# A change to a kernel

A Trainium2 kernel in raw Bass. Each change is traced through the code before it is run; then its result is given, and at the end why.

## The inputs

From the reference program:

~~~python
kernel_name = 'mk_flamingo_gated_d2_seqx_r2_5f6f96'
~~~

The reference program's inputs, by name, type and shape:

~~~text
x: float32 [8, 512, 512]
ctx_1024: float32 [8, 512, 512]
g_xattn: float32 [2]
g_ffn: float32 [2]
L0_xattn_Wq: float32 [512, 512]
L0_xattn_bq: float32 [512]
L0_xattn_Wk: float32 [512, 512]
L0_xattn_bk: float32 [512]
L0_xattn_Wv: float32 [512, 512]
L0_xattn_bv: float32 [512]
L0_xattn_Wo: float32 [512, 512]
L0_xattn_bo: float32 [512]
L0_ffn_w_gate: float32 [1536, 512]
L0_ffn_w_up: float32 [1536, 512]
L0_ffn_w_down: float32 [512, 1536]
L1_xattn_Wq: float32 [512, 512]
L1_xattn_bq: float32 [512]
L1_xattn_Wk: float32 [512, 512]
L1_xattn_bk: float32 [512]
L1_xattn_Wv: float32 [512, 512]
L1_xattn_bv: float32 [512]
L1_xattn_Wo: float32 [512, 512]
L1_xattn_bo: float32 [512]
L1_ffn_router_w: float32 [512, 8]
L1_ffn_router_b: float32 [8]
L1_ffn_w1: float32 [8, 512, 1024]
L1_ffn_b1: float32 [8, 1024]
L1_ffn_w2: float32 [8, 1024, 512]
L1_ffn_b2: float32 [8, 512]
~~~

## The kernel

This version passes the check below. Parts that the changes do not touch are left out, as marked.

~~~python
from contextlib import ExitStack
import numpy as np
import concourse.bass as bass
from concourse import mybir
F32 = mybir.dt.float32
F32R = mybir.dt.float32r
BF16 = mybir.dt.bfloat16
I16 = mybir.dt.int16
U16 = mybir.dt.uint16
I32 = mybir.dt.int32
U32 = mybir.dt.uint32
ALU = mybir.AluOpType
ACT = mybir.ActivationFunctionType
AX = mybir.AxisListType
P = 128
B, S, D = 8, 512, 512
T = B * S
NT = T // P
DT = D // P
ST = S // P
H, HD = 16, 32
HG = P // HD
G = H // HG
# ... lines 24 to 33 left out
    def sem(name):
        made.append(nc.alloc_semaphore(tag + name))
        return made[-1]
    return sem
def f32(ap):
# ... lines 39 to 44 stand in the diff
    keys_of = [(max(0, q - span), q + 1) if masked else (0, ST) for q in range(ST)]
    queries_of = [(k, min(ST, k + span + 1)) if masked else (0, ST) for k in range(ST)]
    NY = B * G
    PW = (span + 1) * P if masked else S
    with ExitStack() as ctx:
        def sb(name, shape, dt=F32):
            return ctx.enter_context(nc.sbuf_tensor(tag + name, shape, dt))
        def ps(name, shape, dt=F32):
            return ctx.enter_context(nc.psum_tensor(tag + name, shape, dt))
        sem = stage_semaphores(nc, ctx, tag)
        w_hi = sb("w_hi", [P, 3, DT, D], F32R)
        w_lo = sb("w_lo", [P, 3, DT, D], F32R)
        wo = sb("wo", [P, DT, D])
        bo_row = sb("bo_row", [P, D])
        ctx_raw = sb("ctx_raw", [P, DT, S])
        ctx_hi = sb("ctx_hi", [P, DT, S], F32R)
        ctx_lo = sb("ctx_lo", [P, DT, S], F32R)
        x_tile = sb("x_tile", [P, ST, D])
        ht_hi = sb("ht_hi", [P, DT, S], F32R)
        ht_lo = sb("ht_lo", [P, DT, S], F32R)
        qk_hi = sb("qk_hi", [P, 2, 2, S], F32R)
        qk_lo = sb("qk_lo", [P, 2, 2, S], F32R)
        NR = 3 * HD + 1
        q_stack = sb("q_stack", [P, 2, HG, S], F32R)
        k_stack = sb("k_stack", [P, 2, HG, S], F32R)
        v_sb = sb("v_sb", [P, ST, D])
        probs = sb("probs", [P, 2, HG, PW])
        negmax = sb("negmax", [P, HG, ST])
        negmax_t = sb("negmax_t", [HG * ST, P], F32R)
        sums = sb("sums", [P, S])
# ... lines 75 to 98 stand in the diff
            mask_row = sb("mask_row", [P, PW], BF16)
            cos_t = sb("cos_t", [P, S])
            sin_t = sb("sin_t", [P, S])
            swap = sb("swap", [P, 2, S])
# ... lines 103 to 107 left out
        psm = ps("psm", [P, 512])
# ... lines 109 to 143 left out
        s_nm_p = sem("s_nm_p")
        s_nm_t = sem("s_nm_t")
        s_st = sem("s_st")
# ... lines 147 to 152 stand in the diff
        s_o = sem("s_o")
        s_o_out = sem("s_o_out")
        s_res = [sem("s_res0"), sem("s_res1")]
# ... lines 156 to 158 left out
        s_ve_o = sem("s_ve_o")
        s_rstd_o = sem("s_rstd_o")
        s_nmr_o = sem("s_nmr_o")
# ... lines 162 to 168 stand in the diff
        MU = 2 if masked else 1
        STACK = 16 * 2 * 3 * HG
        NCONST = 16 * (7 + 3 * masked)
        M_STEPS = [range(0, 3), range(3, 6), range(6, 8), range(0)]
# ... lines 173 to 179 stand in the diff
        def fillers(b, g, k):
            y, ahead, behind = b * G + g, b + 1 < B, b > 0
            if k == 0:
                return [("qk", 2 * (y + 2) + Q), ("qk", 2 * (y + 2) + K)] if y + 2 < NY else []
            if (g, k) == (0, 1):
                return [("v", b * ST + 3)]
            if g == 1 and k in (1, 2):
                return [("t", (b + 1) * ST + 2 * k - 2), ("t", (b + 1) * ST + 2 * k - 1)] if ahead else []
            if (g, k) in O_STEPS:
                return [("o", (b - 1) * ST + O_STEPS.index((g, k)))] if behind else []
            if g == 3 and k:
                return [("v", (b + 1) * ST + k - 1)] if ahead else []
            return []
        order = [("t", t) for t in range(ST)] + [("qk", n) for n in range(4)] + [("v", t) for t in range(3)]
        for y in range(NY):
            for k in range(ST):
                order += fillers(y // G, y % G, k)
# ... lines 197 to 205 left out
        def _(sp):
            def rows_of(a, o):
                return a[o // ST, o % ST * P:(o % ST + 1) * P, :]
            def to_stack(y):
                for kind, dst, parts in ((Q, q_stack, (qk_hi, qk_hi, qk_lo)), (K, k_stack, (qk_hi, qk_lo, qk_hi))):
                    sp.wait_ge(s_lo, 2 * y + kind + 1)
                    for part, src in enumerate(parts):
                        for j in range(HG):
                            sp.dma_start(f32(dst[HD * part:HD * part + HD, y % 2, j, :]),
                                         f32(src[HD * j:HD * j + HD, y % 2, kind, :])).then_inc(s_stack[y % 2], 16)
            def maximum_rows(y):
                sp.wait_ge(s_nm_t, y + 1)
                row = f32(q_stack[3 * HD:NR, y % 2, :, :]).rearrange("r j (t q) -> r (j t) q", t=ST)
# ... lines 219 to 227 left out
            def load_residual(o):
# ... lines 229 to 232 left out
                    sp.wait_ge(s_bvo, 1)
                sp.dma_start(x_new[:, o % 2, :], rows_of(x_in, o)).then_inc(s_res[o % 2], 16)
            def store(o):
# ... lines 236 to 242 stand in the diff
                if m == 1:
                    load_ctx(0)
            loads = [(ident[:], consts["ident"]), (b_col[Q][:], cols["bq"]), (b_col[K][:], cols["bk"]),
                     (bv_col[:], cols["bv"]), (bo_row[:], bo_in), (gate_col[:], gate), (wo[:], w_in[3])]
            if masked:
# ... lines 248 to 254 left out
            for b in range(B):
                for g in range(G):
                    y, o = b * G + g, (b - 1) * ST
                    if b and g != 1:
                        load_residual(o + g)
                    if y + 1 < NY:
                        if y:
                            sp.wait_ge(s_st, y * ST * HG)
# ... lines 263 to 272 left out
                    if y + 1 < NY:
# ... lines 274 to 276 left out
                load_residual((B - 1) * ST + t)
                if t:
                    store((B - 1) * ST + t - 1)
# ... lines 280 to 286 stand in the diff
                sp.wait_ge(s_last, 17)
        @block.scalar
        def _(act):
            def context(b, d):
                act.wait_ge(s_ctx_in, (b + 1) * 16)
                if b and d == 0:
                    act.wait_ge(s_qk, 2 * b * G)
                    act.wait_ge(s_v, b * ST)
                act.activation(ctx_hi[:, d, :], ctx_raw[:, d, :], ACT.Copy).then_inc(s_ctx_hi, 1)
            def transposed(n):
                t = n % ST
                act.wait_ge(s_t, n + 1)
                act.activation(ht_hi[:, :, t * P:(t + 1) * P], bank("t", n).rearrange("p (d t) -> p d t", d=DT),
                               ACT.Copy).then_inc(s_ht_hi, 1)
            def queries_keys(n):
# ... lines 302 to 306 left out
                act.activation(dst, bank("qk", n), ACT.Identity,
                               bias=b_col[kind][:, y % G:y % G + 1]).then_inc(done, 1)
            def turned(n):
                y, kind = n // 2, n % 2
                act.wait_ge(s_rope, n + 1)
                act.activation(qk_hi[:, y % 2, kind, :], f32(qk_lo[:, y % 2, kind, :]), ACT.Copy).then_inc(s_hi, 1)
            def values(n):
                act.wait_ge(s_v, n + 1)
                if n >= ST:
                    act.wait_ge(s_pv, (n // ST * G - 1) * ST + n % ST + 1)
                act.activation(v_sb[:, n % ST, :], bank("v", n), ACT.Copy).then_inc(s_v_out, 1)
            def exponential(y, k, j):
                q0, q1 = queries_of[k]
# ... lines 320 to 325 stand in the diff
            def take_out(y):
                b, g = y // G, y % G
                act.wait_ge(s_pv, (y + 1) * ST)
                if y:
# ... lines 330 to 345 stand in the diff
                act.activation(w_hi[:, m], raw_of[m], ACT.Copy).then_inc(s_w_hi, 1)
            for d in range(DT):
                context(0, d)
# ... lines 349 to 351 left out
            act.activation(w_hi[:, 2], raw_of[2], ACT.Copy).then_inc(s_w_hi, 1)
            act.wait_ge(s_const, NCONST)
            act.activation(tanh_g[:], gate_col[:], ACT.Tanh).then_inc(s_tanh, 1)
# ... lines 355 to 361 left out
            def evacuate(b, g, k):
                y, n = b * G + g, 2 * (b * G + g + 2)
# ... lines 364 to 401 left out
        def _(pool):
# ... lines 403 to 406 left out
            def deviation(n):
                t = n % ST
                pool.wait_ge(s_ve, n + 1)
                pool.tensor_tensor(rstd[:, t:t + 1], ve[:, t:t + 1], halfneg[:], ALU.pow).then_inc(s_rstd, 1)
            def deviation_out(o):
                i = o % 2
                pool.wait_ge(s_ve_o, o + 1)
                pool.tensor_tensor(rstd_o[:, i:i + 1], ve_o[:, i:i + 1], halfneg[:], ALU.pow).then_inc(s_rstd_o, 1)
# ... lines 415 to 420 left out
            def normalise_heads(y, t):
                cut = slice(t * P, (t + 1) * P)
                slot = att_slot(y // G, y % G)
# ... lines 424 to 429 stand in the diff
            pool.wait_ge(s_setup, 2)
            for t in range(ST):
                deviation(t)
# ... lines 433 to 438 left out
                    turn(n)
            pool.wait_ge(s_bo, 2)
            for b in range(B):
# ... lines 442 to 475 stand in the diff
                add_bias((B - 1) * ST + t)
                deviation_out((B - 1) * ST + t)
        @block.vector
        def _(dve):
            def stats(n):
# ... lines 481 to 487 left out
                dve.tensor_scalar(ve[:, t:t + 1], mv[:, t, 1:2], EPS, None, ALU.add).then_inc(s_ve, 1)
            def normalise(n):
                t = n % ST
                dve.wait_ge(s_rstd, n + 1)
                dve.tensor_scalar(x_tile[:, t, :], x_tile[:, t, :], mv[:, t, 0:1], rstd[:, t:t + 1],
                                  ALU.subtract, ALU.mult).then_inc(s_hn, 1)
            def transposed_low(n):
                t = n % ST
                cut = (slice(None), slice(None), slice(t * P, (t + 1) * P))
# ... lines 497 to 499 left out
            def low(n):
# ... lines 501 to 505 left out
                else:
                    dve.scalar_tensor_tensor(dst, bank("qk", n), b_col[kind][:, y % G:y % G + 1], hi,
                                             ALU.add, ALU.subtract).then_inc(s_lo, 1)
# ... lines 509 to 514 left out
            def turn(n):
# ... lines 516 to 519 left out
                dve.tensor_tensor(lin, lin, swap[:, kind, :], ALU.add).then_inc(s_rope, 1)
            def maximum(y, i):
                q, j = i // 2, i % 2 * 2
                k0, k1 = keys_of[q]
                dve.wait_ge(s_pa, y * NM + i + 1)
                if masked:
                    for u in range(2):
                        tile = pa[:, u, k0 * P:k1 * P]
                        dve.tensor_tensor_reduce(tile, tile, mask_row[:, PW - (k1 - k0) * P:PW], 1.0, -3.0e38,
                                                 ALU.add, ALU.max, negmax[:, j + u, q:q + 1]).then_inc(s_max, 1)
                else:
                    dve.tensor_reduce(negmax[:, j:j + 2, q:q + 1], pa[:], AX.X, ALU.max).then_inc(s_max, 1)
            def maxima_to_rows(y):
                dve.wait_ge(s_nm_p, y + 1)
                if y:
                    dve.wait_ge(s_mrow[(y - 1) % 2], ((y - 1) // 2 + 1) * 16)
                dve.tensor_scalar(negmax_t[:], pa[0:HG * ST, 0, 0:P], -1.0, None, ALU.mult).then_inc(s_nm_t, 1)
# ... lines 537 to 543 stand in the diff
                dve.wait_ge(s_xb, o + 1)
                dve.scalar_tensor_tensor(x_new[:, i, :], bank("o", o), tanh_g[:], x_new[:, i, :],
                                         ALU.mult, ALU.add).then_inc(s_o_out, 1)
                dve.wait_ge(s_o_out, o + 1)
                dve.bn_stats(bn_o[:, i, :], x_new[:, i, :]).then_inc(s_bn_o, 1)
# ... lines 549 to 551 left out
                dve.tensor_scalar(ve_o[:, i:i + 1], mv_o[:, i, 1:2], EPS, None, ALU.add).then_inc(s_ve_o, 1)
            def out_scale(o):
                i = o % 2
                dve.wait_ge(s_rstd_o, o + 1)
                dve.scalar_tensor_tensor(nmr_o[:, i:i + 1], mv_o[:, i, 0:1], -1.0, rstd_o[:, i:i + 1],
                                         ALU.mult, ALU.mult).then_inc(s_nmr_o, 1)
# ... lines 558 to 564 stand in the diff
            for t in range(ST):
                stats(t)
            for t in range(ST):
# ... lines 568 to 570 left out
            dve.memset(f32(k_stack[3 * HD:NR]), 1.0).then_inc(s_setup, 1)
# ... lines 572 to 576 left out
            for g in range(G):
                dve.tensor_scalar(x_new[:, 0, g * P:(g + 1) * P], ident[:], 0.0, bv_col[:, g:g + 1],
                                  ALU.mult, ALU.add).then_inc(s_bv, 1)
            if masked:
# ... lines 581 to 596 left out
            for i in range(NM):
                maximum(0, i)
            maxima_to_rows(0)
            dve.wait_ge(s_bvo, 1)
            dve.tensor_tensor(bo_row[:], bo_row[:], po[:], ALU.add).then_inc(s_bo, 1)
            dve.wait_ge(s_bo, 1)
            dve.wait_ge(s_tanh, 1)
            dve.tensor_scalar(bo_row[:], bo_row[:], tanh_g[:], None, ALU.mult).then_inc(s_bo, 1)
            for b in range(B):
                ahead = b + 1 < B
                for g in range(G):
# ... lines 608 to 620 stand in the diff
                    if b and g:
                        out_stats(o + (0, 0, 1, 3)[g])
                    if g == 1 and ahead:
                        normalise((b + 1) * ST)
                        normalise((b + 1) * ST + 1)
                    if more:
                        maximum(y + 1, 3)
                    if later:
                        swap_halves(n + Q) if rope else low(n + Q)
                    if more:
                        maximum(y + 1, 4)
                    if later:
                        swap_halves(n + K) if rope else low(n + K)
                    if more:
                        maximum(y + 1, 5)
                    if g == 1 and ahead:
                        normalise((b + 1) * ST + 2)
# ... lines 638 to 643 stand in the diff
                    if g == 1 and ahead:
                        transposed_low((b + 1) * ST)
# ... lines 646 to 652 stand in the diff
                        out_max(o + 2)
                    if b >= 2 and g == 0:
                        out_max(o - 1)
# ... lines 656 to 663 stand in the diff
                    if rope and later:
                        turn(n + Q)
                        turn(n + K)
                        low(n + Q)
                        low(n + K)
                    if g == 0 and ahead:
# ... lines 670 to 675 left out
            for t in range(ST):
                invert_sums(NY - 1, t)
            out_max(last - 1)
            for o in range(last, NT):
# ... lines 680 to 684 left out
            if hmax_out is not None:
                dve.wait_ge(s_hmax, NT)
                dve.tensor_reduce(hmax_all[:], hmax[:], AX.X, ALU.max).then_inc(s_last, 1)
        @block.tensor
        def _(pe):
            def open_tile(kind, n):
                before = place[kind, n] - 2
                if before >= 0:
                    pe.wait_ge(*taken(*order[before]))
                return bank(kind, n)
            def three_passes(out, lhs, rhs, between):
                for d in range(DT):
                    (lh, ll), (rh, rl) = lhs(d), rhs(d)
                    for n, (l, r) in enumerate(((lh, rh), (lh, rl), (ll, rh))):
                        mm = pe.matmul(out, l, r, start=(d == 0 and n == 0), stop=(d == DT - 1 and n == 2))
# ... lines 700 to 702 left out
            def project_qk(n, between):
# ... lines 704 to 708 left out
                cut = slice(g * P, (g + 1) * P)
                three_passes(open_tile("qk", n), lambda d: (w_hi[:, kind, d, cut], w_lo[:, kind, d, cut]),
                             lambda d: (hi[:, d, :], lo[:, d, :]), between).then_inc(s_qk, 1)
            def project_v(n, between):
                cut = slice(n % ST * P, (n % ST + 1) * P)
                three_passes(open_tile("v", n), lambda d: (ctx_hi[:, d, cut], ctx_lo[:, d, cut]),
                             lambda d: (w_hi[:, 2, d, :], w_lo[:, 2, d, :]), between).then_inc(s_v, 1)
            def transpose(n, between):
                out = open_tile("t", n)
                pe.wait_ge(s_hn, n + 1)
                for d in range(DT):
                    mm = pe.transpose(out[:, d * P:(d + 1) * P], x_tile[:, n % ST, d * P:(d + 1) * P], ident[:])
                mm.then_inc(s_t, 1)
                between()
            def project_out(n, between):
                b, t = n // ST, n % ST
                out = open_tile("o", n)
                pe.wait_ge(s_norm, (b * G + G - 1) * ST + t + 1)
                for g in range(G):
                    mm = pe.matmul(out, att[:, att_slot(b, g), t * P:(t + 1) * P], wo[:, g, :],
# ... lines 729 to 731 left out
                mm.then_inc(s_o, 1)
            def score_max(y, i):
# ... lines 734 to 741 left out
                for u in range(2):
                    j = i % 2 * 2 + u
                    rows = slice(HD * j, HD * j + HD)
                    mm = pe.matmul(pa[:, u, k0 * P:k1 * P], qk_hi[rows, y % 2, Q, q * P:(q + 1) * P],
                                   qk_hi[rows, y % 2, K, k0 * P:k1 * P], start=True, stop=True)
                mm.then_inc(s_pa, 1)
            def transpose_maxima(y):
                pe.wait_ge(s_max, (y + 1) * NM * MU)
                pe.transpose(pa[0:HG * ST, 0, 0:P], negmax[:].rearrange("p j q -> p (j q)"), ident[:]).then_inc(s_nm_p, 1)
            def score(y, k, j):
# ... lines 752 to 756 left out
                if n >= 2:
                    pe.wait_ge(s_exp, n - 1)
                out = pst[:, n % 2, :]
                mm = pe.matmul(out[:, q0 * P:q1 * P], k_stack[0:NR, y % 2, j, k * P:(k + 1) * P],
                               q_stack[0:NR, y % 2, j, q0 * P:q1 * P], start=True, stop=not masked)
                if masked:
                    far = k + span < ST
                    mm = pe.matmul(out[:, k * P:(k + 1) * P], ident_b[:], masks[:, 1, :], start=False, stop=not far)
                    if far:
                        mm = pe.matmul(out[:, (q1 - 1) * P:q1 * P], ident_b[:], masks[:, 0, :],
                                       start=False, stop=True)
                mm.then_inc(s_st, 1)
            def value_products(y, k, with_ones):
                b, g = y // G, y % G
                q0, q1 = queries_of[k]
# ... lines 772 to 778 stand in the diff
                for j in range(HG):
                    h = g * HG + j
                    lhs = ones[:] if with_ones else v_sb[:, k, h * HD:(h + 1) * HD]
# ... lines 782 to 789 stand in the diff
                if t == 0:
                    pe.wait_ge(s_const, NCONST)
                transpose(t, nothing)
# ... lines 793 to 799 left out
            pe.wait_ge(s_bv, G)
            for g in range(G):
                mm = pe.matmul(po[:], x_new[:, 0, g * P:(g + 1) * P], wo[:, g, :], start=(g == 0), stop=(g == G - 1))
            mm.then_inc(s_bvo, 1)
# ... lines 804 to 808 left out
            for b in range(B):
                for g in range(G):
                    y = b * G + g
                    for k in range(ST):
                        maxima = iter(M_STEPS[k] if y + 1 < NY else ())
# ... lines 814 to 817 left out
                        before = (y, k - 1) if k else (y - 1, ST - 1)
# ... lines 819 to 821 left out
                        if k == 3 and y + 1 < NY:
                            transpose_maxima(y + 1)
                        if before[0] >= 0:
                            value_products(*before, False)
# ... lines 826 to 832 stand in the diff
                                project_qk(n, row_maxima)
                            if kind == "v":
                                project_v(n, row_maxima)
                            if kind == "t":
                                transpose(n, row_maxima)
# ... lines 838 to 845 stand in the diff
IT = I // P
QBLOCK = 32
QMAX_A = 2.0 ** 15 - 1.0
# ... lines 849 to 884 left out
def mlp_weights(nc, weights, ident_in, ident, gate_w, up_w, spill):
    with ExitStack() as ctx:
        def sb(name, shape, dt=F32):
            return ctx.enter_context(nc.sbuf_tensor("mw_" + name, shape, dt))
        sem = stage_semaphores(nc, ctx, "mw_")
# ... lines 890 to 899 left out
        pt = ctx.enter_context(nc.psum_tensor("mw_pt", [P, 2, 512], F32))
# ... lines 901 to 922 left out
        def where(b, m, c):
            if m == 2:
                return down_hi[:, c % 2], down_lo[:, c % 2]
            cut = bass.ds(b * (3 * P) + c * P, P)
            return tuple(w[:, :, cut] for w in (gate_w, up_w)[m])
        @block.sync
        def _(sp):
# ... lines 930 to 943 left out
        def _(dve):
# ... lines 945 to 948 left out
            with dve.Fori(0, RB) as b:
# ... lines 950 to 955 left out
                for n, (m, c) in enumerate(units):
# ... lines 957 to 959 left out
                    dve.tensor_reduce(amax[:, u, :], v, AX.X, ALU.max, apply_absolute_value=True).then_inc(s_amax, 1)
# ... lines 961 to 964 left out
                    dve.reciprocal(rstep[:, u, :], step[:, u, :]).then_inc(s_rstep, 1)
# ... lines 966 to 978 left out
        def _(pe):
            pe.wait_ge(s_ident, 16)
            with pe.Fori(0, RB) as b:
                for n in range(NU):
                    pe.wait_ge(s_wq, b * NU + n + 1)
                    pe.wait_ge(s_lo, b * NU + n + 1)
                    for d in range(DT):
                        mm = pe.transpose(pt[:, n % 2, d * P:(d + 1) * P], wq[:, n % 2, d * P:(d + 1) * P], ident[:])
                    mm.then_inc(s_pt, 1)
        @block.scalar
        def _(act):
            with act.Fori(0, RB) as b:
                for n, (m, c) in enumerate(units):
                    if m == 2:
                        before = b * 2 + c // 2 + 1 if c % 2 == 0 else b + 1
                        act.wait_ge(s_down[c % 2], before * 32)
                    passed(act, s_pt, b * NU + n + 1, s_passed_act)
                    hi, _ = where(b, m, c)
                    act.activation(hi, pt[:, n % 2, :].rearrange("p (d o) -> p d o", d=DT), ACT.Copy).then_inc(s_hi, 1)
def sigmoid_u16(dve, sig, out):
    return dve.tensor_scalar(out, sig, SIG_ONE, SIG_ONE - 1.0, ALU.mult, ALU.min)
def mlp_inner(nc, m, h_in, hmax_in, ident, weights, spill, silu_q, scale, inv, peak, peak_all, mix, find_scale):
    with ExitStack() as ctx:
        def sb(name, shape, dt=F32):
            return ctx.enter_context(nc.sbuf_tensor(f"mi{m}_" + name, shape, dt))
        sem = stage_semaphores(nc, ctx, f"mi{m}_")
# ... lines 1005 to 1021 left out
        pt = ctx.enter_context(nc.psum_tensor(f"mi{m}_pt", [P, 2, 512], F32))
        pm = ctx.enter_context(nc.psum_tensor(f"mi{m}_pm", [P, 4, 512], F32))
# ... lines 1024 to 1074 left out
        def _(sp):
# ... lines 1076 to 1096 left out
        def _(act):
            def widen(b, t):
                act.wait_ge(s_pt, b * ST + t + 1)
                act.wait_ge(s_int, b * ST + t + 3)
                act.activation(h_q[:, t % 2, :], h_int[:, t % 2, :], ACT.Copy).then_inc(s_q, 1)
            def hi(b, v, t):
                act.wait_ge(s_pt, b * ST + t + 3)
                act.activation(ht_hi[:, v, :, t * P:(t + 1) * P], pt[:, t % 2, :].rearrange("p (d t) -> p d t", d=DT),
                               ACT.Copy).then_inc(s_hi, 1)
            def silu_to_int(i):
# ... lines 1107 to 1110 left out
                act.activation(cells(b, n), raw[:, n % 2], ACT.Copy, scale=inv["silu"][:]).then_inc(s_silu_int, 1)
            def body(b, v, more, half):
                for n in range(IT):
# ... lines 1114 to 1118 left out
                    act.activation(out[:, n // 2 % 2, n % 2, :], pm[:, n % 4, :], ACT.Copy).then_inc(s_out, 1)
                    if more and n in WIDEN:
                        widen(b + 1, WIDEN.index(n))
                    if m == 1:
                        i = b * IT + n
                        if half == 0 and n % 2 == 0:
                            passed(act, s_raw[0], (b * (IT // 2) + n // 2 + 1) * 16, s_passed_act)
                            act.activation(cells(b, n), raw[:, 0], ACT.Copy, scale=inv["gate"][:]).then_inc(s_gate_int[0], 1)
# ... lines 1127 to 1147 left out
        def _(pool):
# ... lines 1149 to 1159 left out
        def _(dve):
# ... lines 1161 to 1231 left out
        def _(pe):
            def turn(b, t):
                pe.wait_ge(s_q, b * ST + t + 3)
                pe.wait_ge(s_lo, b * ST + t + 1)
                for d in range(DT):
                    mm = pe.transpose(pt[:, t % 2, d * P:(d + 1) * P], h_q[:, t % 2, d * P:(d + 1) * P], ident[:])
                mm.then_inc(s_pt, 1)
            def body(b, v, more, half):
                pe.wait_ge(s_lo, b * ST + ST + 2)
                for n in range(IT):
                    pe.wait_ge(s_out, b * IT + n + 1)
                    cut = slice(n * P, (n + 1) * P)
                    for d in range(DT):
                        ops = ((w_hi, ht_hi), (w_hi, ht_lo), (w_lo, ht_hi))
                        for p, (w, h) in enumerate(ops):
                            mm = pe.matmul(pm[:, n % 4, :], w[:, d, cut], h[:, v, d, :],
# ... lines 1248 to 1255 left out
def mlp_product(nc, spill, silu_q, scale, inv, peak, peak_all, mix, find_scale):
    with ExitStack() as ctx:
        def sb(name, shape, dt=F32):
            return ctx.enter_context(nc.sbuf_tensor("mp_" + name, shape, dt))
        sem = stage_semaphores(nc, ctx, "mp_")
# ... lines 1261 to 1278 left out
        def _(sp):
# ... lines 1280 to 1285 left out
        def _(act):
# ... lines 1287 to 1295 left out
        def _(dve):
# ... lines 1297 to 1318 left out
        def _(pool):
            pool.wait_ge(s_top, NPAIR + 1)
            pool.partition_all_reduce(peak_all[:, 0:1], peak[:, 0:1], P, bass.bass_isa.ReduceOp.max).then_inc(s_all, 1)
def mlp_down(nc, spill, silu_q, up_w, x_in, x_out, gate, scale, inv):
    with ExitStack() as ctx:
        def sb(name, shape, dt=F32):
            return ctx.enter_context(nc.sbuf_tensor("md_" + name, shape, dt))
        sem = stage_semaphores(nc, ctx, "md_")
# ... lines 1327 to 1335 left out
        x_new = sb("x_new", [P, 2, D])
        gate_col = sb("gate_col", [P, 1])
        tanh_g = sb("tanh_g", [P, 1])
        factor = sb("factor", [P, 1])
        pd = ctx.enter_context(nc.psum_tensor("md_pd", [P, 2, ST, 512], F32))
# ... lines 1341 to 1360 left out
        def _(sp):
# ... lines 1362 to 1391 left out
        def _(act):
# ... lines 1393 to 1402 left out
        def _(dve):
# ... lines 1404 to 1444 left out
        def _(pe):
            pe.wait_ge(s_wd, 32)
            with pe.Fori(0, B // 2) as bb:
                for v in range(2):
                    for c in range(NP):
# ... lines 1450 to 1452 left out
                        for t in range(ST):
                            cut = slice(t * P, (t + 1) * P)
                            for k in range(2):
                                i = 2 * c + k
                                ops = ((p_hi, 0), (p_hi, 1), (p_lo, 0))
                                for p, (lhs, part) in enumerate(ops):
                                    mm = pe.matmul(pd[:, v, t, :], lhs[:, c % 2, k, cut], wd[part][:, i, :],
                                                   start=(i == 0 and p == 0), stop=(i == IT - 1 and p == 2))
                        mm.then_inc(s_used, 1)
E_N = 8
# ... lines 1463 to 1467 left out
CT = 5
# ... lines 1469 to 1482 left out
def route(nc, h_in, router_w, router_b, gate, consts, tokens, token_of, slot_of, weight):
    with ExitStack() as ctx:
        def sb(name, shape, dt=F32):
            return ctx.enter_context(nc.sbuf_tensor("r_" + name, shape, dt))
        def ps(name, shape):
            return ctx.enter_context(nc.psum_tensor("r_" + name, shape, F32))
        sem = stage_semaphores(nc, ctx, "r_")
# ... lines 1490 to 1494 left out
        before = sb("before", [P, P])
        ones = sb("ones", [P, P])
# ... lines 1497 to 1499 left out
        gate_col = sb("gate_col", [P, 1])
        tanh_g = sb("tanh_g", [P, 1])
# ... lines 1502 to 1528 left out
        s_exp = sem("s_exp")
# ... lines 1530 to 1546 left out
        def _(sp):
# ... lines 1548 to 1560 left out
        def _(act):
# ... lines 1562 to 1572 left out
        def _(pe):
            def logits(bb, n):
# ... lines 1575 to 1579 left out
                for d in range(DT):
                    mm = pe.matmul(pl[:, v, t * E_N:(t + 1) * E_N], h_t[:, n % 2, d * P:(d + 1) * P], rw[:, d, :],
# ... lines 1582 to 1584 left out
            with pe.Fori(0, B // 2) as bb:
                for n in range(2 * ST):
# ... lines 1587 to 1590 left out
                    for d in range(DT):
                        mm = pe.transpose(pt[:, n % 2, d * P:(d + 1) * P], h[:, v, t, d * P:(d + 1) * P], ident[:])
# ... lines 1593 to 1603 left out
        def _(dve):
# ... lines 1605 to 1682 left out
        def _(pool):
# ... lines 1684 to 1689 left out
def experts(nc, h_in, w1, w2, b1, b2, ident_in, token_of, expert_out):
    rows = h_in.rearrange("b s d -> (b s) d")
    with ExitStack() as ctx:
        def sb(name, shape, dt=F32):
            return ctx.enter_context(nc.sbuf_tensor("e_" + name, shape, dt))
        sem = stage_semaphores(nc, ctx, "e_")
        HALF = CW // 2
# ... lines 1697 to 1715 left out
        pt = ctx.enter_context(nc.psum_tensor("e_pt", [P, 2, 512], F32))
        ph = ctx.enter_context(nc.psum_tensor("e_ph", [P, 2, 2, 512], F32))
        po = ctx.enter_context(nc.psum_tensor("e_po", [P, 2, 512], F32))
# ... lines 1719 to 1742 left out
        def load(sp, e):
            first = isinstance(e, int)
# ... lines 1745 to 1758 left out
        def _(sp):
# ... lines 1760 to 1772 left out
        def _(pool):
# ... lines 1774 to 1779 left out
            with pool.Fori(0, E_N) as e:
# ... lines 1781 to 1783 left out
                for half in range(2):
                    cut = slice(half * W2CUT, (half + 1) * W2CUT)
# ... lines 1786 to 1789 left out
        def _(act):
# ... lines 1791 to 1797 left out
            with act.Fori(0, E_N) as e:
# ... lines 1799 to 1801 left out
                for c in range(CE):
                    for f in range(FT):
# ... lines 1804 to 1810 left out
                        if c == 0 and f in (1, 3):
                            cut = slice(f // 2 * W2CUT, (f // 2 + 1) * W2CUT)
# ... lines 1813 to 1816 left out
        def _(dve):
            def put_index(n, c):
                dve.tensor_copy(index[:, c, :], token_of[:, bass.ds(n * CT, CT)]).then_inc(s_index, 1)
            def transposed(n, c):
                for s in range(CT):
                    cut = (slice(None), slice(None), slice(s * P, (s + 1) * P))
# ... lines 1823 to 1846 left out
        def _(pe):
            def transpose(n, c, e):
                pe.wait_ge(s_x[c], (e + 1) * (CT * 16))
                for s in range(CT):
                    pe.wait_ge(s_xt, n * CT + s + 1)
                    for d in range(DT):
                        mm = pe.transpose(pt[:, (c * CT + s) % 2, d * P:(d + 1) * P], x[:, c, s, d * P:(d + 1) * P], ident[:])
# ... lines 1854 to 1888 left out
        def sb(name, shape, dt=F32):
            return ctx.enter_context(nc.sbuf_tensor("c_" + name, shape, dt))
        sem = stage_semaphores(nc, ctx, "c_")
# ... lines 1892 to 2038 left out
~~~

## The check

Each version is built for the chip and then run in the instruction-level simulator with its race detector on. The run must end, and the outputs must be finite and agree with the reference within bounds. A version can fail by a data race, a semaphore race, a deadlock, NaN or inf, wrong values, a read of memory that it has not written, or a refusal by the build. The simulator fills memory that was never written with NaN and refuses most reads of bytes that still belong to an earlier tile.

## Change 1, to the kernel above

~~~diff
--- before.py
+++ after.py
@@ -39,6 +39,7 @@
     return ap.bitcast(F32)
 def attention(nc, layer, x_in, x_out, h_out, hmax_out, ctx_t, w_in, cols, bo_in, gate, consts):
     rope = masked = layer == 1
+    presum = not masked
     tag = f"a{layer}_"
     SCALE = float(HD) ** -0.5
     span = WINDOW // P
@@ -75,24 +76,32 @@
         att = sb("att", [P, G + 2, S])
         ones = sb("ones", [P, HD])
         ident = sb("ident", [P, P])
-        b_col = [sb("bq_col", [P, G]), sb("bk_col", [P, G])]
-        bv_col = sb("bv_col", [P, G])
-        gate_col = sb("gate_col", [P, 1])
-        tanh_g = sb("tanh_g", [P, 1])
+        small = sb("small", [P, 6 * ST + 4 * 2 + 4])
+        columns = iter(range(6 * ST + 4 * 2 + 4))
+        def few(n):
+            first = [next(columns) for _ in range(n)][0]
+            return small[:, first:first + n]
+        b_col = [few(G), few(G)]
+        bv_col = few(G)
+        gate_col = few(1)
+        tanh_g = few(1)
         bn = sb("bn", [P, ST, 6])
         mv = sb("mv", [P, ST, 2])
-        ve = sb("ve", [P, ST])
-        rstd = sb("rstd", [P, ST])
-        halfneg = sb("halfneg", [P, 1])
+        ve = few(ST)
+        rstd = few(ST)
+        halfneg = few(1)
         x_new = sb("x_new", [P, 2, D])
-        h_new = sb("h_new", [P, 2, D])
+        NH = 1 if presum else 2
+        h_new = sb("h_new", [P, NH, D])
+        if presum:
+            acc = sb("acc", [P, HG, S])
         bn_o = sb("bn_o", [P, 2, 6])
         mv_o = sb("mv_o", [P, 2, 2])
-        ve_o = sb("ve_o", [P, 2])
-        rstd_o = sb("rstd_o", [P, 2])
-        nmr_o = sb("nmr_o", [P, 2])
+        ve_o = few(2)
+        rstd_o = few(2)
+        nmr_o = few(2)
         hmax = sb("hmax", [P, NT])
-        hmax_all = sb("hmax_all", [P, 1])
+        hmax_all = few(1)
         if masked:
             ident_b = sb("ident_b", [P, P], BF16)
             masks = sb("masks", [P, 2, P], BF16)
@@ -147,6 +156,8 @@
         s_exp = sem("s_exp")
         s_pv = sem("s_pv")
         s_sums = sem("s_sums")
+        s_add_p = sem("s_add_p")
+        s_add_v = sem("s_add_v")
         s_po_out = sem("s_po_out")
         s_recip = sem("s_recip")
         s_norm = sem("s_norm")
@@ -162,7 +173,7 @@
         s_h = sem("s_h")
         s_hmax = sem("s_hmax")
         s_store_x = [sem("s_store_x0"), sem("s_store_x1")]
-        s_store_h = [sem("s_store_h0"), sem("s_store_h1")]
+        s_store_h = [sem(f"s_store_h{i}") for i in range(NH)]
         s_last = sem("s_last")
         block = ctx.enter_context(nc.Block())
         NM = 2 * ST
@@ -173,7 +184,12 @@
         SETUP = 8 if masked else 3
         Q, K = 0, 1
         O_STEPS = [(0, 3), (1, 3), (2, 1), (2, 3)]
-        H_STEPS = [(1, 2), (2, 2), (3, 0)]
+        H_STEPS = [(1, 2), (2, 2), (3, 1)]
+        ADDS_P, ADDS_V = 2 + HG + HG, 2
+        def added(y, k, j):
+            if k < 2:
+                return (s_add_p, y * ADDS_P + j + 1) if j < 2 else (s_add_v, y * ADDS_V + j - 1)
+            return s_add_p, y * ADDS_P + 2 + (k - 2) * HG + j + 1
         SWAP = [(i + HD // 2) % HD for i in range(HD)]
         raw_of = [att[:, 0:DT, :], v_sb[:],
                   probs[:].rearrange("p a j q -> p (a j q)")[:, 0:DT * D].rearrange("p (d q) -> p d q", d=DT)]
@@ -236,7 +252,7 @@
                 sp.wait_ge(s_o_out, o + 1)
                 sp.dma_start(rows_of(x_out, o), x_new[:, o % 2, :]).then_inc(s_store_x[o % 2], 16)
                 sp.wait_ge(s_h, o + 1)
-                sp.dma_start(rows_of(h_out, o), h_new[:, o % 2, :]).then_inc(s_store_h[o % 2], 16)
+                sp.dma_start(rows_of(h_out, o), h_new[:, o % NH, :]).then_inc(s_store_h[o % NH], 16)
             load_x(0)
             for m in range(3):
                 sp.dma_start(raw_of[m], w_in[m]).then_inc(s_w[m], 16)
@@ -280,7 +296,8 @@
             store(NT - 1)
             for i in range(2):
                 sp.wait_ge(s_store_x[i], NT // 2 * 16)
-                sp.wait_ge(s_store_h[i], NT // 2 * 16)
+            for i in range(NH):
+                sp.wait_ge(s_store_h[i], NT // NH * 16)
             if hmax_out is not None:
                 sp.wait_ge(s_last, 1)
                 sp.dma_start(hmax_out, hmax_all[:]).then_inc(s_last, 16)
@@ -320,6 +337,8 @@
                 n = (y * ST + k) * HG + j
                 if j == 0 and y * ST + k >= 2:
                     act.wait_ge(s_pv, y * ST + k - 1)
+                if presum and y * ST + k >= 2:
+                    act.wait_ge(*added(*divmod(y * ST + k - 2, ST), j))
                 act.wait_ge(s_st, n + 1)
                 act.activation(probs[:, k % 2, j, 0:(q1 - q0) * P], pst[:, n % 2, q0 * P:q1 * P],
                                ACT.Exp, scale=SCALE).then_inc(s_exp, 1)
@@ -330,16 +349,17 @@
                     act.wait_ge(s_norm, y * ST)
                 if b and (g >= 2 or b >= 2):
                     act.wait_ge(s_o, (b if g >= 2 else b - 1) * ST)
-                act.activation(sums[:], psm[:], ACT.Copy).then_inc(s_sums, 1)
+                if not presum:
+                    act.activation(sums[:], psm[:], ACT.Copy).then_inc(s_sums, 1)
                 act.activation(att[:, att_slot(b, g), :], po[:], ACT.Copy).then_inc(s_po_out, 1)
             def scaled(o):
                 i = o % 2
                 act.wait_ge(s_nmr_o, o + 1)
-                if o >= 2:
-                    act.wait_ge(s_store_h[i], o // 2 * 16)
+                if o >= NH:
+                    act.wait_ge(s_store_h[o % NH], o // NH * 16)
                     if hmax_out is not None:
-                        act.wait_ge(s_hmax, o - 1)
-                act.activation(h_new[:, i, :], x_new[:, i, :], ACT.Identity,
+                        act.wait_ge(s_hmax, o + 1 - NH)
+                act.activation(h_new[:, o % NH, :], x_new[:, i, :], ACT.Identity,
                                bias=nmr_o[:, i:i + 1], scale=rstd_o[:, i:i + 1]).then_inc(s_h, 1)
             for m in (Q, K):
                 act.wait_ge(s_w[m], 16)
@@ -424,6 +444,14 @@
                 pool.wait_ge(s_recip, y * ST + t + 1)
                 pool.wait_ge(s_po_out, y + 1)
                 pool.tensor_tensor(att[:, slot, cut], att[:, slot, cut], sums[:, cut], ALU.mult).then_inc(s_norm, 1)
+            def add_probs(y, k, j):
+                if k == 1 and j == 0 and y:
+                    pool.wait_ge(s_sums, y)
+                if k >= 2:
+                    pool.wait_ge(*added(y, k - 1, j))
+                pool.wait_ge(s_exp, (y * ST + k) * HG + j + 1)
+                pool.tensor_tensor(acc[:, j, :], probs[:, 0, j, :] if k == 1 else acc[:, j, :], probs[:, k % 2, j, :],
+                                   ALU.add).then_inc(s_add_p, 1)
             def add_bias(o):
                 pool.wait_ge(s_res[o % 2], (o // 2 + 1) * 16)
                 pool.tensor_tensor(x_new[:, o % 2, :], x_new[:, o % 2, :], bo_row[:], ALU.add).then_inc(s_xb, 1)
@@ -442,34 +470,40 @@
                 ahead = b + 1 < B
                 for g in range(G):
                     y, o = b * G + g, (b - 1) * ST
+                    if b >= 2 and g == 0:
+                        deviation_out(o - 1)
                     if g == 0 and ahead:
                         deviation((b + 1) * ST)
                         deviation((b + 1) * ST + 1)
-                    if b and g == 1:
-                        deviation_out(o)
-                    if b and g == 2:
-                        deviation_out(o + 1)
-                        add_bias(o + 2)
-                    if b and g == 3:
-                        add_bias(o + 3)
+                    if g == 1 and ahead:
+                        deviation((b + 1) * ST + 2)
+                        deviation((b + 1) * ST + 3)
+                    if b and g:
+                        deviation_out(o + g - 1)
+                    if b and g >= 2:
+                        add_bias(o + g)
                     if rope and y + 2 < NY:
                         turn(2 * (y + 2) + Q)
                         turn(2 * (y + 2) + K)
+                    if presum:
+                        add_probs(y, 1, 0)
+                        add_probs(y, 1, 1)
+                        for j in range(HG):
+                            add_probs(y, 2, j)
+                        if y:
+                            normalise_heads(y - 1, 0)
                     if g == 1 and ahead:
                         for d in range(DT):
                             context(b + 1, d)
                     if y:
-                        for t in range(ST):
+                        for t in range(1 if presum else 0, ST):
                             normalise_heads(y - 1, t)
-                    if g == 0 and ahead:
-                        deviation((b + 1) * ST + 2)
-                        deviation((b + 1) * ST + 3)
-                    if b and g == 0:
-                        add_bias(o)
-                    if b and g == 1:
-                        add_bias(o + 1)
-                    if b and g >= 2:
-                        deviation_out(o + g)
+                    if b and g < 2:
+                        add_bias(o + g)
+                    if presum:
+                        for j in range(HG):
+                            add_probs(y, 3, j)
+            deviation_out((B - 1) * ST - 1)
             for t in range(ST):
                 normalise_heads(NY - 1, t)
             for t in range(ST):
@@ -537,7 +571,14 @@
             def invert_sums(y, t):
                 cut = slice(t * P, (t + 1) * P)
                 dve.wait_ge(s_sums, y + 1)
-                dve.reciprocal(sums[:, cut], sums[:, cut]).then_inc(s_recip, 1)
+                if presum and y:
+                    dve.wait_ge(s_norm, (y - 1) * ST + t + 1)
+                dve.reciprocal(sums[:, cut], (psm if presum else sums)[:, cut]).then_inc(s_recip, 1)
+            def add_probs(y, j):
+                if y:
+                    dve.wait_ge(s_sums, y)
+                dve.wait_ge(s_exp, (y * ST + 1) * HG + j + 1)
+                dve.tensor_tensor(acc[:, j, :], probs[:, 0, j, :], probs[:, 1, j, :], ALU.add).then_inc(s_add_v, 1)
             def out_stats(o):
                 i = o % 2
                 dve.wait_ge(s_o, o + 1)
@@ -558,7 +599,7 @@
             def out_max(o):
                 if hmax_out is not None:
                     dve.wait_ge(s_h, o + 1)
-                    dve.tensor_reduce(hmax[:, o:o + 1], h_new[:, o % 2, :], AX.X, ALU.max,
+                    dve.tensor_reduce(hmax[:, o:o + 1], h_new[:, o % NH, :], AX.X, ALU.max,
                                       apply_absolute_value=True).then_inc(s_hmax, 1)
             dve.memset(ones[:], 1.0).then_inc(s_setup, 1)
             dve.memset(halfneg[:], -0.5).then_inc(s_setup, 1)
@@ -608,13 +649,13 @@
                     y, o = b * G + g, (b - 1) * ST
                     more, later = y + 1 < NY, y + 2 < NY
                     n = 2 * (y + 2)
+                    if more:
+                        for i in M_STEPS[0]:
+                            maximum(y + 1, i)
                     if b >= 2 and g == 0:
                         out_scale(o - 1)
                     if b and g == 3:
                         out_scale(o + 2)
-                    if more:
-                        for i in M_STEPS[0]:
-                            maximum(y + 1, i)
                     if g == 0 and ahead:
                         stats((b + 1) * ST)
                         stats((b + 1) * ST + 1)
@@ -638,6 +679,9 @@
                         normalise((b + 1) * ST + 3)
                     if b and g in (1, 2):
                         out_scale(o + g - 1)
+                    if presum:
+                        add_probs(y, 2)
+                        add_probs(y, 3)
                     if more:
                         for i in M_STEPS[2]:
                             maximum(y + 1, i)
@@ -646,7 +690,8 @@
                         transposed_low((b + 1) * ST + 1)
                     if y:
                         invert_sums(y - 1, 0)
-                        invert_sums(y - 1, 1)
+                        if not presum:
+                            invert_sums(y - 1, 1)
                     if b and g == 2:
                         out_stats(o + 2)
                     if b and g == 3:
@@ -656,8 +701,8 @@
                     if more:
                         maxima_to_rows(y + 1)
                     if y:
-                        invert_sums(y - 1, 2)
-                        invert_sums(y - 1, 3)
+                        for t in range(1 if presum else 2, ST):
+                            invert_sums(y - 1, t)
                     if g == 1 and ahead:
                         transposed_low((b + 1) * ST + 2)
                         transposed_low((b + 1) * ST + 3)
@@ -772,7 +817,8 @@
                 if not with_ones:
                     pe.wait_ge(s_exp, (y * ST + k + 1) * HG)
                     if k == 0:
-                        pe.wait_ge(s_sums, y)
+                        if not presum:
+                            pe.wait_ge(s_sums, y)
                         pe.wait_ge(s_po_out, y)
                     if g == 0:
                         pe.wait_ge(s_v_out, b * ST + k + 1)
@@ -782,8 +828,15 @@
                     mm = pe.matmul((psm if with_ones else po)[HD * j:HD * j + HD, q0 * P:q1 * P], lhs,
                                    probs[:, k % 2, j, 0:(q1 - q0) * P], start=(k == 0), stop=(k == ST - 1),
                                    skip_group_check=masked)
-                if with_ones:
+                if with_ones or presum:
                     mm.then_inc(s_pv, 1)
+            def sum_products(y):
+                pe.wait_ge(*added(y, ST - 1, HG - 1))
+                if y:
+                    pe.wait_ge(s_recip, y * ST)
+                for j in range(HG):
+                    mm = pe.matmul(psm[HD * j:HD * j + HD, :], ones[:], acc[:, j, :], start=True, stop=True)
+                mm.then_inc(s_sums, 1)
             def nothing():
                 pass
             for t in range(ST):
@@ -826,7 +879,7 @@
                         score(y, k, 2)
                         score(y, k, 3)
                         row_maxima()
-                        if before[0] >= 0:
+                        if before[0] >= 0 and not presum:
                             value_products(*before, True)
                         for kind, n in fillers(b, g, k):
                             if kind == "qk":
@@ -838,8 +891,13 @@
                             if kind == "o":
                                 project_out(n, row_maxima)
                         row_maxima()
+                        if presum and k == 0 and y:
+                            sum_products(y - 1)
             value_products(NY - 1, ST - 1, False)
-            value_products(NY - 1, ST - 1, True)
+            if presum:
+                sum_products(NY - 1)
+            else:
+                value_products(NY - 1, ST - 1, True)
             for t in range(ST):
                 project_out((B - 1) * ST + t, nothing)
 I = 1536
~~~

### Trace

1. Diff in order.
- `presum = not masked`: layer 0 takes the new path.
- Small columns move into one `small` tensor of 36 columns. `h_new` gets NH slots (1 for presum). `acc` [P, 4, 512] is new.
- `s_add_p`, `s_add_v` are new; `s_store_h` has NH entries. `H_STEPS` third entry moves to (3, 1). `added()` maps an add to a semaphore count.
- The store and the final waits use NH. `exponential` waits on `added`. `take_out` drops the copy of `psm`. `scaled` uses NH.
- Pool: `add_probs`, plus reordered `deviation`, `deviation_out`, `add_bias`, `normalise_heads`.
- DVE: `invert_sums` reads `psm`; `add_probs` for j = 2, 3; `out_max` uses NH; `out_scale` comes after the first maxima.
- PE: `value_products` increments `s_pv` in its only remaining call; `sum_products` is new.

2. Columns of `small`: 4+4+4+1+1 = 14, ve and rstd make 22, halfneg 23, ve_o, rstd_o, nmr_o 29, hmax_all 30. That is within 36, and `few` hands out consecutive disjoint ranges. Slices keep the names and shapes of the readers.

3. Space, layer 0, visible tensors. w_hi and w_lo 48 KiB, wo 8, bo_row 2, ctx three times 8 = 24, x_tile 8, ht 16, qk 16, stacks 32, v_sb 8, probs 16, sums 2, att 12, x_new 4, h_new 2, acc 8: 206 KiB = 210944 bytes. Small ones padded to 32: 64+512+128+512+160+96+32+64+32+128 = 1728. Total 212672 against about 212,800: little more than a hundred bytes left. Lines 103 to 107 are left out; pa, pst, po, psm and a two-bank work tile would fill the eight PSUM banks, so they are probably PSUM. The sum fits narrowly; tensors held outside `attention` are not shown.

4. Counts of `added`. Pool order is (1,0),(1,1), (2,0..3), (3,0..3): 10 per y. `added(y,2,j)` gives 10y+3+j and `added(y,3,j)` gives 10y+7+j, the last being 10y+10. DVE gives 2y+1 and 2y+2 for j = 2, 3, matching `y * ADDS_V + j - 1`. All match; each semaphore has one incrementing engine.

5. Could `exponential` overwrite a `probs` slot still being read? For (y,2,j) it waits for the k=1 add, which reads both slots; (y,3,j) waits for the same; (y+1,0,j) waits for `added(y,2,j)`; (y+1,1,j) for `added(y,3,j)`. PE readers are covered by `act.wait_ge(s_pv, y * ST + k - 1)`. The increment sits on the last matmul; the Trainium skill's TensorE page has matmuls complete in program order.

6. `acc` hazards. The k=1 write waits `s_sums >= y`, so `sum_products(y-1)` has read `acc`; DVE has the same wait. At k=2, Pool waits `added(y,1,j)`, which for j = 2, 3 is `s_add_v`. Its own earlier writes are waited for too. `sum_products(y)` waits for 10y+10; DVE's part is reached through Pool's wait. For y = 31 the tail calls it after `value_products(31, 3, False)`.

7. `psm`: four matmuls, each `start=True`, in separate quadrants at 0, 32, 64, 96. They wait `s_recip >= 4y`, all reads of y-1. `invert_sums(y,t)` waits `s_sums >= y+1` and `s_norm >= (y-1)*4+t+1` before overwriting `sums[:, cut]`. ACT no longer touches `psm`. A VectorE read of fp32 PSUM into SBUF is legal. Without the old ones matmuls, `ones` is still ordered: its memset is DVE's first instruction and PE has long waited on later DVE work.

8. Is there a cycle through PE? At (y,0) the end waits for Pool's add(y-1,3,3). Pool reaches it after `normalise_heads(y-2,3)`, which needs DVE `invert_sums(y-2,3)` after `maxima_to_rows(y)`, which waits for `transpose_maxima(y)`, issued by PE at (y-1,3). All earlier. exp(y,0,j) needs only `added(y-1,2,j)`, before Pool's normalising. DVE `add_probs(y,2)` sits after maxima 3 to 5 (PE step k=1) and before 6, 7 (k=2); PE's score(y,3,0) needs exp(y,2,2), which needs that add, and nothing before the add on DVE needs k=3. For g=1 it follows `normalise(+3)`, whose `deviation(+3)` is at Pool's start of g=1 and whose stats are apparently at DVE's g=0 end (left out).

9. `project_out` at (0,3) needs `normalise_heads(y-1,0)`. Pool does it after adds k=2, hence exp(y,2,3); DVE's `invert_sums(y-1,0)` follows maxima 6, 7. Both belong to k=2, so there is no circle. Pool's `context` at g=1 needs ACT's context (call site left out), required by PE's qk at (2,0); Pool has no need of (2,0) for the preceding adds.

10. Single `h_new`. `scaled(o)` waits store_h >= 16o, meaning store(o-1) landed, and `s_hmax >= o`. scaled(o+2) at (3,1) needs out_max(o+1), presumably at DVE's g=2 end in lines left out. out_scale(o+2) now follows maxima 0 to 2 of k=0, and (3,1) lies past k=0. load_residual(o+3) at the start of g=3 apparently waits for store(o+1), so SP has already issued it. Only one h store is in flight at once; the final wait is 32*16.

11. `deviation_out` order: g=1 o, g=2 o+1, g=3 o+2, next g=0 o+3; after the loop tile 27, before `normalise_heads(NY-1, t)`. No index is skipped or repeated: b=7 ends at 26, then 27, then 28 to 31. For b=1, g=0 nothing is due. rstd_o slot reuse is ordered by out_stats(o+2), add_bias(o+2), the load, and store(o) with its `s_h` wait.

12. Tail: scaled(28) needs out_max(27), placed before the loop over the last tiles, and store(27). Where out_max(o-1) stands for 29 to 31 is in lines left out; any place up to just after out_scale(o) suffices.

13. Masked layer: NH = 2 keeps the old waits (`o + 1 - 2 = o - 1`). Deviations move from an iteration's end to the next one's start, before anything that needs them. out_scale behind maxima 0 to 2 needs only k=0 score_max work on PE.

14. Weighing: no visible line leaves a race; sums in fp32 keep the values. The riskiest new access is the overwrite of `acc` at k=1, closed by the waits on `s_sums`. Remaining risk is the narrow SBUF margin and a cycle through left-out SP or ACT lines with a single `h_new`. The forecast is a pass.

Verdict before the run: it passes the check (chance of passing: 77 in 100).

### Result

The version passed the check. It also gave the right result on a Trainium2 chip.

## Why change 1 passed

A near version failed with a data race:

~~~text
RaceCondition: Single-core race (core 0)
READ(a0_acc) without proper synchronization with prior op WRITE(a0_acc) which is Pool instruction #19, but this READ is only synchronized with Pool instructions through #18.
Prior Instruction I-3610 :  PL TensorTensor wait:S[a0_s_exp]>=9 out=[dt.float32@a0_acc_set:[[2048, 128], [1, 512]]] in=[dt.float32@a0_acc_set:[[2048, 128], [1, 512]], dt.float32@a0_probs_set:[[4096, 128], [1, 512]]] op=AluOpType.add  update:S[a0_s_add_p]++1
[cut]
~~~

From that version to this one:

~~~diff
--- before.py
+++ after.py
@@ -448,6 +448,6 @@
                 if k == 1 and j == 0 and y:
                     pool.wait_ge(s_sums, y)
-                if k == 2 and j >= 2:
-                    pool.wait_ge(*added(y, 1, j))
+                if k >= 2:
+                    pool.wait_ge(*added(y, k - 1, j))
                 pool.wait_ge(s_exp, (y * ST + k) * HG + j + 1)
                 pool.tensor_tensor(acc[:, j, :], probs[:, 0, j, :] if k == 1 else acc[:, j, :], probs[:, k % 2, j, :],
~~~

The easiest place to break is Pool adding into `acc` again at k = 3 after its own k = 2 add to the same slice. Each `add_probs` on Pool runs `pool.wait_ge(s_exp, (y * ST + k) * HG + j + 1)`, but ACT's exponential for (y, 3, j) waits only for `added(y, 1, j)`. That says nothing about the k = 2 write. The line that closes it is `if k >= 2:` with `pool.wait_ge(*added(y, k - 1, j))`. For (0, 3, 0) this is `s_add_p` >= 3, the increment of the add (0, 2, 0).

The near version waited only under `if k == 2 and j >= 2:`. Its message names a Pool write waiting `S[a0_s_exp]>=9`, which is y = 0, k = 2, j = 0, as Pool #19. The reader is cut off. It is likely the Pool add (0, 3, 0): ACT had waited `s_add_p` >= 2 before the exponential (0, 2, 1), which accounts for "only synchronized with Pool instructions through #18". The k = 2 adds were already covered through ACT, whose exponential for (y, 2, j) waits on `added(y, 0, j)`, the same count as the k = 1 add.

The message does not name the reader's engine; with the code it gives the deciding rule: a Pool read of what an earlier Pool instruction wrote needs a wait that covers that write's completion, or an explicit drain between them. The near version on a chip: not run.

The trace in hindsight. Step 6 decided it: "Its own earlier writes are waited for too" covers the k = 3 read, though it neither quotes `added(y, k - 1, j)` nor shows that ACT's wait reaches only k = 1. Step 14 named the overwrite at k = 1 as riskiest instead; the near run failed on a later add. The pass settles the narrow margin of step 3 and the feared cycle for this build. Steps 3, 8, 9, 10 and 12 leaned on left-out lines.

To carry over. When Pool accumulates in place over several instructions, check each read-back for a wait on the completion count of the immediately preceding write to that slice; a wait chained through another engine may cover only an earlier one.
